# A change to a kernel

A Trainium2 kernel in Tile for eight cores. Each change is traced through the code before it is run; then its result is given, and at the end why.

## The inputs

From the reference program:

~~~python
kernel_name = 'mk_vit_tower_d1_tok_img1024_r4_d50052'
~~~

The reference program's inputs, by name, type and shape, before any split over the cores:

~~~text
x: bfloat16 [16, 256, 256, 1]
L0_tok_Wa: bfloat16 [1024, 1]
L0_tok_ba: bfloat16 [1]
L0_tok_Wd1: bfloat16 [3072, 3]
L0_tok_bd1: bfloat16 [3]
L0_tok_Wd2: bfloat16 [12288, 3]
L0_tok_bd2: bfloat16 [3]
L0_tok_Wd3: bfloat16 [49152, 3]
L0_tok_bd3: bfloat16 [3]
L0_attn_Wq: bfloat16 [256, 256]
L0_attn_bq: bfloat16 [256]
L0_attn_Wk: bfloat16 [256, 256]
L0_attn_bk: bfloat16 [256]
L0_attn_Wv: bfloat16 [256, 256]
L0_attn_bv: bfloat16 [256]
L0_ffn_w1: bfloat16 [1024, 256]
L0_ffn_b1: bfloat16 [1024]
L0_ffn_w2: bfloat16 [256, 1024]
L0_ffn_b2: bfloat16 [256]
~~~

## The kernel

This version passes the check below.

~~~python
import math
import numpy as np
import ml_dtypes
import concourse.tile as tile
import concourse.bass as bass
from concourse import mybir
from concourse.libnrt import PhysicalAddress
from concourse.replica_groups import logical_to_physical_core_id, get_dma_mask_from_physical
BF = mybir.dt.bfloat16
F16 = mybir.dt.float16
F32 = mybir.dt.float32
U16 = mybir.dt.uint16
I32 = mybir.dt.int32
DLIM = 1e20
ALU = mybir.AluOpType
ACTF = mybir.ActivationFunctionType
AX = mybir.AxisListType
EPS = 1e-5
def input_shard_spec():
    return {"x": (("core_a", "core_b", "hbm"), None, None, None)}
def _tables():
    cols = {}
    parts = []
    off = 0
    def add(name, a):
        nonlocal off
        full = np.zeros((128, a.shape[1]), np.float32)
        full[: a.shape[0]] = a
        cols[name] = (off, a.shape[1])
        parts.append(full)
        off += a.shape[1]
    p = np.arange(128)
    add("ident", np.eye(128))
    m2 = np.zeros((128, 128))
    m2[p, p // 2] = 1
    m2[p, 64 + p // 2] = np.where(p % 2 == 0, 1, -1)
    add("m2", m2)
    m3 = np.zeros((128, 128))
    m3[p, p // 4] = 1
    m3[p, 32 + p // 4] = np.where(p % 4 < 2, 1, -1)
    add("m3", m3)
    add("g2", (p[:, None] % 64 == np.arange(64)[None]).astype(np.float32))
    add("g3", ((p[:, None] % 32 == np.arange(32)[None]) & (p[:, None] < 64)).astype(np.float32))
    add("r1", np.full((128, 1), 0.5))
    add("r2", np.stack([0.25 * (p // 64 == i) for i in range(2)], 1))
    add("r3c", np.stack([0.125 * (p // 32 == i) for i in range(2)], 1))
    split = off
    add("i4", np.eye(128) / 4)
    add("ni4", -np.eye(128) / 4)
    add("s2", m2.T / 16)
    add("ns2", -m2.T / 16)
    add("r3", m3.T / 64)
    add("nr3", -m3.T / 64)
    bk = np.zeros((128, 2, 16))
    for ot in range(2):
        bk[p, ot, 8 * ot + p // 16] = 1
    add("bk", bk.reshape(128, 32))
    bfa = np.concatenate(parts, 1).astype(ml_dtypes.bfloat16)
    sel = np.zeros((128, 4, 7))
    sel[64:, 0, 0] = 1
    sel[:64, 1, 1] = 1
    sel[64:, 1, 2] = 1
    sel[:32, 2, 6] = 1
    sel[32:64, 2, 3] = 1
    sel[:32, 3, 4] = 1
    sel[32:64, 3, 5] = 1
    lnp = np.full((128, 2), -1e30)
    for pp in range(128):
        for s in range(2):
            t = 2 * pp + s
            n = t if t < 64 else (63 - (t - 192) if t >= 192 else 0)
            if n > 0:
                lnp[pp, s] = math.log(n)
    par = np.stack([(p % 32 < 16), (p % 32 >= 16)], 1).astype(np.float32)
    f = np.concatenate([sel.reshape(128, 28), lnp, par, np.minimum(lnp, 0)], 1).astype(np.float32)
    fo = {"sel": (0, 28), "lnp": (28, 2), "par": (30, 2), "lnp0": (32, 2)}
    wm = np.where(np.abs(p[:, None] // 32 - np.arange(256)[None] // 64) <= 1, 0.0, -1e30).astype(ml_dtypes.bfloat16)
    return bfa, cols, split, f, fo, wm
class Sched:
    LAT = 0.13
    def __init__(self, slots):
        self.ops = []
        self.w = {}
        self.r = {}
        self.slots = slots
        self.avail = {}
    def have(self, key, t):
        self.avail[key] = t
    def op(self, engs, fn, r=(), w=(), ps=(), bonus=0.0, name=""):
        k = len(self.ops)
        deps = set()
        t0 = 0.0
        for x in r:
            if x in self.w:
                deps.update(self.w[x])
            elif x in self.avail:
                t0 = max(t0, self.avail[x])
            else:
                raise KeyError(x)
            self.r.setdefault(x, set()).add(k)
        for x in w:
            deps.update(self.r.get(x, ()))
            deps.update(self.w.get(x, ()))
            self.w[x] = {k}
            self.r[x] = set()
        deps.discard(k)
        self.ops.append(dict(engs=engs, fn=fn, deps=deps, t0=t0, ps=ps, bonus=bonus, name=name))
        return k
    def run(self, free, dummy, dummy_cost, dummy_until):
        ops = self.ops
        n = len(ops)
        succ = [[] for _ in ops]
        for k, o in enumerate(ops):
            for d in o["deps"]:
                succ[d].append(k)
        pr = [0.0] * n
        for k in range(n - 1, -1, -1):
            c = min(ops[k]["engs"].values())
            pr[k] = c + max([pr[j] + self.LAT for j in succ[k]], default=0.0)
        prio = [pr[k] + ops[k]["bonus"] for k in range(n)]
        fin = [None] * n
        eng_of = [None] * n
        left = {}
        for k, o in enumerate(ops):
            for p in o["ps"]:
                left[p] = left.get(p, 0) + 1
        slot_free = {s: 0.0 for s in self.slots}
        order = []
        todo = set(range(n))
        def ready(k, e):
            o = ops[k]
            t = o["t0"]
            for d in o["deps"]:
                if fin[d] is None:
                    return None
                t = max(t, fin[d] + (0.0 if e == "T" and eng_of[d] == "T" else self.LAT))
            for p in o["ps"]:
                if p.slot is None:
                    c = [slot_free[s] for s in p.allowed if slot_free[s] is not None]
                    if not c:
                        return None
                    t = max(t, min(c))
            return t
        while todo:
            cand = []
            for k in todo:
                for e, c in ops[k]["engs"].items():
                    t = ready(k, e)
                    if t is not None:
                        cand.append((max(t, free[e]), e, k, c))
            if not cand:
                raise RuntimeError("stuck: " + str([ops[k]["name"] for k in sorted(todo)][:20]))
            best = {}
            for st, e, k, c in cand:
                if k not in best or st + c < best[k]:
                    best[k] = st + c
            cand = [x for x in cand if x[0] + x[3] <= best[x[2]] + 0.05]
            tmin = min(x[0] for x in cand)
            now = [x for x in cand if x[0] <= tmin + 1e-9]
            now.sort(key=lambda x: (-prio[x[2]], x[0] + x[3]))
            st, e, k, c = now[0]
            alt = [x for x in cand if x[1] == e and prio[x[2]] > prio[k] + 0.3 and x[0] < st + 0.4 * c]
            if alt:
                alt.sort(key=lambda x: (x[0], -prio[x[2]]))
                st, e, k, c = alt[0]
            if e == "T" and st < dummy_until:
                while free["T"] + dummy_cost <= st - 0.02:
                    order.append(("dummy", "T"))
                    free["T"] += dummy_cost
            for p in ops[k]["ps"]:
                if p.slot is None:
                    c_ = [(slot_free[s], s) for s in p.allowed if slot_free[s] is not None]
                    p.slot = min(c_)[1]
                    slot_free[p.slot] = None
            fin[k] = st + c
            eng_of[k] = e
            free[e] = st + c
            for p in ops[k]["ps"]:
                left[p] -= 1
                p.last = max(p.last, fin[k])
                if left[p] == 0:
                    slot_free[p.slot] = p.last + self.LAT
            todo.discard(k)
            order.append((k, e))
        for k, e in order:
            if k == "dummy":
                dummy()
            else:
                ops[k]["fn"](e)
        return max(f for f in fin)
class Direct:
    def op(self, engs, fn, r=(), w=(), ps=(), bonus=0.0, name=""):
        for p in ps:
            if p.slot is None:
                p.slot = p.allowed[0]
        fn(next(iter(engs)))
class PS:
    def __init__(self, allowed):
        self.allowed = allowed
        self.slot = None
        self.last = 0.0
        self.tile = None
def kernel(tc, ins, outs):
    nc = tc.nc
    out = outs[0]
    x = ins["x"]
    g = lambda k: ins["L0_" + k]
    POOL, SP, ACT = mybir.EngineType.Pool, mybir.EngineType.SP, mybir.EngineType.Activation
    V, S, P, T = nc.vector, nc.scalar, nc.gpsimd, nc.tensor
    bfa, cols, split, ff, fo, wm = _tables()
    wm_d = nc.inline_tensor(wm)
    tab_d = nc.inline_tensor(bfa)
    tabf_d = nc.inline_tensor(ff)
    with tc.sbuf_pool(name="c", bufs=1) as cp, tc.psum_pool(name="pp", bufs=1) as pp, \
            tc.manual_schedule(engines={mybir.EngineType.PE, ACT, mybir.EngineType.DVE, POOL}):
        ct = lambda shape, dt, name: cp.tile(shape, dt, name=name)
        ct2 = lambda shape, dt, name: [cp.tile(shape, dt, name=f"{name}{k}") for k in range(2)]
        SLOTS = {"sp0": 2, "sp1": 2, "pv0": 1, "sm0": 1, "sm1": 1}
        sch = Sched(list(SLOTS))
        op = sch.op
        def psv(p, shape, dt=F32):
            if p.tile is None:
                nb = SLOTS[p.slot]
                p.tile = pp.tile([128, 512 * nb], F32, tag=p.slot, name=p.slot)
            v = p.tile[:]
            n = 1
            for s_ in shape[1:]:
                n *= s_
            if dt != F32:
                v = v.bitcast(dt)
            v = v[0:shape[0], 0:n]
            if len(shape) > 2:
                names = "abcd"[: len(shape) - 1]
                kw = {names[i]: shape[1 + i] for i in range(len(names))}
                v = v.rearrange("p (" + " ".join(names) + ") -> p " + " ".join(names), **kw)
            return v
        def copy(e, o, i):
            if e == "S":
                S.copy(out=o, in_=i)
            elif e == "V":
                V.tensor_copy(out=o, in_=i)
            else:
                P.tensor_copy(out=o, in_=i)
        def scopy(e, o, i, k):
            if e == "S":
                S.activation(o, i, ACTF.Copy, scale=k)
            else:
                (V if e == "V" else P).tensor_scalar(out=o, in0=i, scalar1=k, scalar2=None, op0=ALU.mult)
        EN = {"V": V, "P": P}
        TOK = ("sm0", "sm1", "pv0")
        BIG = ("sp0", "sp1")
        SM = ("sm0", "sm1")
        xt = ct([128, 2, 2, 256], BF, "xt")
        tab = ct([128, bfa.shape[1]], BF, "tab")
        tabf = ct([128, ff.shape[1]], F32, "tabf")
        wd3 = ct([128, 3, 384], BF, "wd3")
        wd2 = ct([128, 2, 192], BF, "wd2")
        wd1 = ct([128, 2, 96], BF, "wd1")
        wa = ct([128, 32], BF, "wa")
        biasb = ct([128, 2, 12], BF, "biasb")
        wqkv = ct([128, 3, 2, 256], BF, "wqkv")
        w1s = ct([128, 8, 256], BF, "w1s")
        w2s = ct([128, 2, 1024], BF, "w2s")
        bkr = ct([2, 128], BF, "bkr")
        bpad = ct([128, 1536], BF, "bpad")
        b2r = ct([128, 256], BF, "b2r")
        b2b = ct([128, 256], F16, "b2b")
        epsb = ct([128, 1], F32, "epsb")
        warm = ct([128, 512], BF, "warm")
        c256 = ct([128, 128], BF, "c256")
        c025 = ct([128, 256], BF, "c025")
        onesb = ct([128, 128], BF, "onesb")
        ones1 = ct([128, 128], F32, "ones1")
        t3 = ct([128, 2, 128], BF, "t3")
        nc.sync.dma_start(out=xt[:, 0], in_=x[0].rearrange("(p s) c o -> p s (c o)", p=128))
        nc.scalar.dma_start(out=xt[:, 1], in_=x[1].rearrange("(p s) c o -> p s (c o)", p=128))
        nc.sync.dma_start(out=wd3[:], in_=g("tok_Wd3").rearrange("(t p c) k -> p t (c k)", t=3, p=128))
        nc.scalar.dma_start(out=tab[:, 0:split], in_=tab_d[:, 0:split])
        S.preload_act_table_set("natural_log_exp_and_others")
        V.memset(warm[:], 0.0)
        V.memset(t3[:], 0.0)
        P.memset(wd2[0:64, 0, :], 0.0)
        P.memset(wd1[0:32, 0, :], 0.0)
        P.memset(wd1[64:128], 0.0)
        P.memset(wa[32:64], 0.0)
        P.memset(wa[64:128], 0.0)
        P.memset(biasb[:], 0.0)
        P.memset(biasb[0:1, :, 11:12], -1e30)
        nc.sync.dma_start(out=wd2[64:128, 0, :], in_=g("tok_Wd2")[0:4096].rearrange("(p c) k -> p (c k)", p=64))
        nc.sync.dma_start(out=wd2[:, 1, :], in_=g("tok_Wd2")[4096:].rearrange("(p c) k -> p (c k)", p=128))
        nc.scalar.dma_start(out=wd1[32:64, 0, :], in_=g("tok_Wd1")[0:1024].rearrange("(p c) k -> p (c k)", p=32))
        nc.scalar.dma_start(out=wd1[0:64, 1, :], in_=g("tok_Wd1")[1024:].rearrange("(p c) k -> p (c k)", p=64))
        nc.scalar.dma_start(out=wa[0:32], in_=g("tok_Wa").rearrange("(p c) k -> p (c k)", p=32))
        for k, sl in (("bd3", (0, 3)), ("bd2", (3, 6)), ("bd1", (6, 9)), ("ba", (9, 10))):
            nc.gpsimd.dma_start(out=biasb[0:1, :, sl[0]:sl[1]], in_=g("tok_" + k)[None, None, :].broadcast_to([1, 2, sl[1] - sl[0]]))
        nc.gpsimd.dma_start(out=tabf[:], in_=tabf_d[:])
        P.memset(ones1[:], 1.0)
        P.memset(epsb[:], EPS)
        P.memset(bpad[:].bitcast(F32), 0.0)
        for i, k in enumerate("qkv"):
            nc.sync.dma_start(out=wqkv[:, i], in_=g("attn_W" + k).rearrange("(t p) e -> p t e", p=128))
        nc.sync.dma_start(out=tab[:, split:], in_=tab_d[:, split:])
        nc.sync.dma_start(out=w2s[:], in_=g("ffn_w2").rearrange("(t p) e -> p t e", p=128))
        nc.sync.dma_start(out=w1s[:], in_=g("ffn_w1").rearrange("(t p) e -> p t e", p=128))
        nc.sync.dma_start(out=bkr[:], in_=g("attn_bk").rearrange("(t p) -> t p", p=128))
        nc.sync.dma_start(out=bpad[0:1, 0:256], in_=g("attn_bq")[None, :])
        nc.sync.dma_start(out=bpad[0:1, 256:512], in_=g("attn_bv")[None, :])
        nc.sync.dma_start(out=bpad[0:1, 512:1536], in_=g("ffn_b1")[None, :])
        nc.sync.dma_start(out=b2r[:], in_=g("ffn_b2")[None, :].broadcast_to([128, 256]))
        P.memset(c025[:], 0.25)
        P.memset(onesb[:], 1.0)
        P.memset(c256[:], 256.0)
        for k, t in dict(x0=2.4, x1=2.9, wd3=3.9, tab=4.2, wd2=4.7, wd1=5.5, wa=6.5, biasb=5.2, tabf=5.5, wq=5.2, wk=6.1, wv=6.5, tab2=7.4,
                         w2s=9.0, w1s=10.6, bkr=11.0, bpad=11.6, b2r=12.0).items():
            sch.have(k, t)
        c = lambda n: tab[:, cols[n][0]:cols[n][0] + cols[n][1]]
        cf = lambda n: tabf[:, fo[n][0]:fo[n][0] + fo[n][1]]
        ident = c("ident")
        dm = pp.tile([128, 512], F32, tag="dm", name="dm")
        def dummy():
            T.matmul(dm[:], warm[:, 0:128], warm[:], start=True, stop=True)
        for k in range(9):
            dummy()
        rr = ct([128, 2, 2, 256], BF, "rr")
        c1 = ct([128, 2, 4, 128], BF, "c1")
        t2 = ct([128, 2, 2, 64], BF, "t2")
        c2 = ct([128, 2, 2, 64], BF, "c2")
        c3 = ct([128, 2, 128], BF, "c3")
        t3v = t3[:, :, 0:64].rearrange("p t (i c) -> p t i c", i=2)
        a1 = c1[:, :, 0]
        AS = (ALU.add, ALU.subtract)
        def tt(e, o, a, b, f):
            EN[e].tensor_tensor(out=o, in0=a, in1=b, op=f)
        B0 = 40.0
        for i in range(2):
            for k in range(2):
                op({"V": 0.2}, lambda e, i=i, k=k: tt(e, rr[:, i, k], xt[:, i, 0], xt[:, i, 1], AS[k]), r=[f"x{i}"], w=[f"rr{i}{k}"], bonus=B0)
            op({"V": 0.335}, lambda e, i=i: tt(e, c1[:, i, 0:2], rr[:, i, :, 0::2], rr[:, i, :, 1::2], ALU.add),
               r=[f"rr{i}0", f"rr{i}1"], w=[f"c1a{i}"], bonus=B0 + 1)
            op({"V": 0.335}, lambda e, i=i: tt(e, c1[:, i, 2:4], rr[:, i, :, 0::2], rr[:, i, :, 1::2], ALU.subtract),
               r=[f"rr{i}0", f"rr{i}1"], w=[f"c1b{i}"], bonus=B0)
        for k in range(2):
            op({"V": 0.2}, lambda e, k=k: tt(e, t2[:, k], a1[:, :, 0::2], a1[:, :, 1::2], AS[k]), r=["c1a0", "c1a1"], w=[f"t2{k}"], bonus=B0 + 1)
        for k in range(2):
            op({"V": 0.135}, lambda e, k=k: tt(e, t3v[:, k], t2[:, 0, :, 0::2], t2[:, 0, :, 1::2], AS[k]), r=["t20"], w=[f"t3{k}"], bonus=B0 + 1)
        p23 = PS(TOK)
        p2 = lambda: psv(p23, [128, 512])[:, 0:256]
        p3 = lambda: psv(p23, [128, 512])[:, 256:512]
        op({"T": 0.22}, lambda e: (T.matmul(p2(), c("m2"), t2[:], start=True, stop=True),
                                   T.matmul(p3(), c("m3"), t3[:], start=True, stop=True)),
           r=["t20", "t21", "t30", "t31", "tab"], w=["p23"], ps=[p23], bonus=B0)
        op({"S": 0.27, "V": 0.33}, lambda e: copy(e, c2[:].rearrange("p t i c -> p (t i c)"), p2()), r=["p23"], w=["c2"], ps=[p23], bonus=B0)
        op({"S": 0.27, "V": 0.33}, lambda e: copy(e, c3[:].rearrange("p t c -> p (t c)"), p3()), r=["p23"], w=["c3"], ps=[p23], bonus=B0)
        wT = ct([128, 3, 2, 256], BF, "wT")
        w1T = ct([128, 2, 1024], BF, "w1T")
        w2T = ct([128, 8, 256], BF, "w2T")
        colb = ct([128, 2], F32, "colb")
        bkd = ct([128, 2, 16], BF, "bkd")
        w2q = ct([128, 8, 256], F16, "w2q")
        w2t = ct([128, 8, 256], BF, "w2t")
        w2c = ct([128, 8, 256], BF, "w2c")
        ptq = PS(BIG)
        for i in range(3):
            def f(e, i=i):
                pq = psv(ptq, [128, 3, 2, 256], BF)
                for et in range(2):
                    for ot in range(2):
                        T.transpose(pq[:, i, et, ot * 128:(ot + 1) * 128], wqkv[:, i, ot, et * 128:(et + 1) * 128], ident)
            op({"T": 0.22}, f, r=["w" + "qkv"[i], "tab"], w=[f"ptq{i}"], ps=[ptq], bonus=20)
        op({"S": 0.48, "V": 0.6}, lambda e: scopy(e, wT[:, 0], psv(ptq, [128, 3, 2, 256], BF)[:, 0], 0.25), r=["ptq0", "ptq1", "ptq2"], w=["wT0"], ps=[ptq], bonus=12)
        for i in (1, 2):
            op({"S": 0.48, "V": 0.6}, lambda e, i=i: copy(e, wT[:, i], psv(ptq, [128, 3, 2, 256], BF)[:, i]), r=["ptq0", "ptq1", "ptq2"], w=[f"wT{i}"], ps=[ptq], bonus=12)
        ptw2 = PS(BIG)
        for hf in range(2):
            def f(e, hf=hf):
                pq = psv(ptw2, [128, 8, 256], BF)
                for k in range(4 * hf, 4 * hf + 4):
                    for dt_ in range(2):
                        T.transpose(pq[:, k, dt_ * 128:(dt_ + 1) * 128], w2s[:, dt_, k * 128:(k + 1) * 128], ident)
            op({"T": 0.43}, f, r=["w2s", "tab"], w=[f"ptw2{hf}"], ps=[ptw2], bonus=18)
        for hf in range(2):
            r = slice(4 * hf, 4 * hf + 4)
            op({"S": 0.9, "V": 1.13}, lambda e, r=r: scopy(e, w2T[:, r], psv(ptw2, [128, 8, 256], BF)[:, r], 256.0),
               r=[f"ptw2{hf}"], w=[f"w2T{hf}"], ps=[ptw2], bonus=10)
        for k in range(4):
            r = slice(2 * k, 2 * k + 2)
            op({"V": 0.2}, lambda e, r=r: V.tensor_single_scalar(out=w2t[:, r].bitcast(U16), in_=w2T[:, r].bitcast(U16), scalar=0x7F80, op=ALU.bitwise_and),
               r=[f"w2T{k // 2}"], w=[f"w2t{k}"], bonus=3)
            op({"V": 0.2, "P": 0.55}, lambda e, r=r: EN[e].tensor_scalar(out=w2t[:, r], in0=w2t[:, r], scalar1=24.0, scalar2=96.0, op0=ALU.mult, op1=ALU.max),
               r=[f"w2t{k}"], w=[f"w2tt{k}"], bonus=3)
            for h_ in range(2):
                r1 = slice(2 * k + h_, 2 * k + h_ + 1)
                op({"V": 0.2, "P": 0.63}, lambda e, r=r1: tt(e, w2c[:, r], w2T[:, r], w2t[:, r], ALU.add), r=[f"w2tt{k}", f"w2T{k // 2}"], w=[f"w2c{k}{h_}"], bonus=3)
                op({"V": 0.2, "P": 0.63}, lambda e, r=r1: tt(e, w2q[:, r], w2c[:, r], w2t[:, r], ALU.subtract), r=[f"w2c{k}{h_}", f"w2tt{k}"], w=[f"w2q{2 * k + h_}"], bonus=3)
        for et in range(2):
            ptw1 = PS(BIG + SM)
            def f(e, et=et, ptw1=ptw1):
                pq = psv(ptw1, [128, 1024], BF)
                for k in range(8):
                    T.transpose(pq[:, k * 128:(k + 1) * 128], w1s[:, k, et * 128:(et + 1) * 128], ident)
            op({"T": 0.43}, f, r=["w1s", "tab"], w=[f"ptw1{et}"], ps=[ptw1], bonus=12)
            op({"S": 0.9, "V": 1.13}, lambda e, et=et, ptw1=ptw1: scopy(e, w1T[:, et], psv(ptw1, [128, 1024], BF), 256.0), r=[f"ptw1{et}"], w=[f"w1T{et}"], ps=[ptw1], bonus=5)
        pbk = PS(TOK)
        op({"T": 0.05}, lambda e: T.transpose(psv(pbk, [128, 2], BF), bkr[:], tab[0:2, 0:2]), r=["bkr", "tab"], w=["pbk"], ps=[pbk], bonus=10)
        op({"S": 0.06, "V": 0.07}, lambda e: copy(e, colb[:], psv(pbk, [128, 2], BF)), r=["pbk"], w=["colb"], ps=[pbk], bonus=10)
        op({"P": 0.2, "V": 0.1}, lambda e: tt(e, bkd[:], c("bk").rearrange("p (t h) -> p t h", t=2), colb[:][:, :, None].broadcast_to([128, 2, 16]), ALU.mult),
           r=["colb", "tab2"], w=["bkd"], bonus=10)
        op({"V": 0.13, "P": 0.35}, lambda e: copy(e, b2b[:], b2r[:]), r=["b2r"], w=["b2b"])
        mk1 = ct([128, 2, 128, 3], BF, "mk1")
        mk2 = ct([128, 64, 3], BF, "mk2")
        mk3 = ct([128, 32, 3], BF, "mk3")
        mk4 = ct([128, 32], BF, "mk4")
        for i in range(2):
            g1 = PS(TOK)
            def f(e, i=i, g1=g1):
                for t in range(3):
                    T.matmul(psv(g1, [128, 128, 3]), c1[:, i, 1 + t, :], wd3[:, t, :], start=t == 0, stop=t == 2)
            op({"T": 0.48}, f, r=[f"c1a{i}", f"c1b{i}", "wd3"], w=[f"g1{i}"], ps=[g1], bonus=B0)
            op({"V": 0.47}, lambda e, i=i, g1=g1: tt(e, mk1[:, i], psv(g1, [128, 128, 3]), ident[:, :, None].broadcast_to([128, 128, 3]), ALU.mult),
               r=[f"g1{i}", "tab"], w=[f"mk1{i}"], ps=[g1], bonus=B0)
        g23 = PS(TOK)
        gv = lambda: psv(g23, [128, 320])
        g2 = lambda: gv()[:, 0:192].rearrange("p (n k) -> p n k", k=3)
        g3 = lambda: gv()[:, 192:288].rearrange("p (n k) -> p n k", k=3)
        g4 = lambda: gv()[:, 288:320]
        def f(e):
            for t in range(2):
                T.matmul(g2(), c2[:, t].rearrange("p i c -> p (i c)"), wd2[:, t, :], start=t == 0, stop=t == 1)
            for t in range(2):
                T.matmul(g3(), c3[:, t], wd1[:, t], start=t == 0, stop=t == 1)
            T.matmul(g4(), c3[:, 0], wa[:], start=True, stop=True)
        op({"T": 0.27}, f, r=["c2", "c3", "wd2", "wd1", "wa"], w=["g23"], ps=[g23], bonus=B0)
        op({"V": 0.27}, lambda e: tt(e, mk2[:], g2(), c("g2")[:, :, None].broadcast_to([128, 64, 3]), ALU.mult), r=["g23", "tab"], w=["mk2"], ps=[g23], bonus=B0)
        op({"V": 0.17}, lambda e: tt(e, mk3[:], g3(), c("g3")[:, :, None].broadcast_to([128, 32, 3]), ALU.mult), r=["g23", "tab"], w=["mk3"], ps=[g23], bonus=B0)
        op({"V": 0.1}, lambda e: tt(e, mk4[:], g4(), c("g3"), ALU.mult), r=["g23", "tab"], w=["mk4"], ps=[g23], bonus=B0)
        o1 = PS(TOK)
        o1v = lambda: psv(o1, [128, 2, 12])
        def f(e):
            T.matmul(o1v(), warm[:, 0:128], biasb[:], start=True, stop=False)
            for i in range(2):
                for k in range(3):
                    T.matmul(o1v()[:, i, k:k + 1], mk1[:, i, :, k], c("r1"), start=False, stop=False)
            for k in range(3):
                T.matmul(o1v()[0:64, :, 3 + k], mk2[:, :, k], c("r2"), start=False, stop=False)
            for k in range(4):
                T.matmul(o1v()[0:32, :, 6 + k], mk3[:, :, k] if k < 3 else mk4[:], c("r3c"), start=False, stop=False)
            T.matmul(o1v(), ident, biasb[:], start=False, stop=True)
        op({"T": 0.6}, f, r=["mk10", "mk11", "mk2", "mk3", "mk4", "biasb", "tab"], w=["o1"], ps=[o1], bonus=B0)
        acc = ct([128, 2, 12], F32, "acc")
        op({"V": 0.09}, lambda e: copy(e, acc[:], o1v()), r=["o1"], w=["acc"], ps=[o1], bonus=B0)
        lg = PS(TOK)
        op({"T": 0.15}, lambda e: T.matmul(psv(lg, [128, 2, 12]), ones1[:], acc[:], start=True, stop=True), r=["acc"], w=["lg"], ps=[lg], bonus=B0)
        lg8 = lambda: psv(lg, [128, 8, 3])
        mx = ct([128, 8], F32, "mx")
        ex = ct([128, 8, 3], F32, "ex")
        dn = ct([128, 8], F32, "dn")
        op({"V": 0.09}, lambda e: V.tensor_reduce(out=mx[:], in_=lg8(), axis=AX.X, op=ALU.max), r=["lg"], w=["mx"], ps=[lg], bonus=B0)
        op({"V": 0.09}, lambda e: tt(e, ex[:], lg8(), mx[:][:, :, None].broadcast_to([128, 8, 3]), ALU.subtract), r=["lg", "mx"], w=["ex0"], ps=[lg], bonus=B0)
        op({"S": 0.11}, lambda e: S.activation(ex[:], ex[:], ACTF.Exp), r=["ex0"], w=["ex1"], bonus=B0)
        op({"V": 0.09}, lambda e: V.tensor_reduce(out=dn[:], in_=ex[:], axis=AX.X, op=ALU.add), r=["ex1"], w=["dn0"], bonus=B0)
        op({"V": 0.12}, lambda e: V.reciprocal(out=dn[:], in_=dn[:]), r=["dn0"], w=["dn"], bonus=B0)
        op({"V": 0.09}, lambda e: tt(e, ex[:], ex[:], dn[:][:, :, None].broadcast_to([128, 8, 3]), ALU.mult), r=["dn", "ex1"], w=["ex"], bonus=B0)
        selp = ct([128, 2, 4, 7], F32, "selp")
        sc = ct([128, 2, 4], F32, "sc")
        e12 = ex[:].rearrange("p (i g) k -> p i (g k)", i=2)
        op({"V": 0.13}, lambda e: tt(e, selp[:], e12[:, :, None, 3:10].broadcast_to([128, 2, 4, 7]),
                                     cf("sel").rearrange("p (s k) -> p s k", s=4)[:, None].broadcast_to([128, 2, 4, 7]), ALU.mult),
           r=["ex", "tabf"], w=["selp"], bonus=B0 - 1)
        op({"V": 0.13}, lambda e: V.tensor_reduce(out=sc[:], in_=selp[:], axis=AX.X, op=ALU.add), r=["selp"], w=["sc"], bonus=B0 - 1)
        c1w = ct([128, 2, 3, 128], BF, "c1w")
        c2w = ct([128, 2, 2, 64], BF, "c2w")
        c3w = ct([128, 2, 2, 32], BF, "c3w")
        h1 = ct([128, 2, 2, 256], BF, "h1")
        for i in range(2):
            bi = B0 - 2 - 8 * i
            for t in range(3):
                op({"V": 0.165, "S": 0.3}, lambda e, i=i, t=t: scopy(e, c1w[:, i, t], c1[:, i, 1 + t], e12[:, i, t:t + 1]),
                   r=["ex", f"c1a{i}", f"c1b{i}"], w=[f"c1w{i}{t}"], bonus=bi)
            op({"V": 0.2}, lambda e, i=i: tt(e, c2w[:, i], c2[:, :, i], sc[:, i, 0:2][:, :, None].broadcast_to([128, 2, 64]), ALU.mult),
               r=["sc", "c2"], w=[f"c2w{i}"], bonus=bi)
            op({"V": 0.14}, lambda e, i=i: tt(e, c3w[:, i], c3[:, :, 32 * i:32 * i + 32], sc[:, i, 2:4][:, :, None].broadcast_to([128, 2, 32]), ALU.mult),
               r=["sc", "c3"], w=[f"c3w{i}"], bonus=bi)
            hp = PS(TOK)
            hpv = lambda j, hp=hp: psv(hp, [128, 2, 512 // 2 // j, j])
            b_ = lambda a, n, j: a[:, None, :, None].broadcast_to([128, 2, n, j])
            def f0(e, hp=hp):
                T.matmul(psv(hp, [128, 512]), warm[:, 0:128], warm[:], start=True, stop=False)
            def f1(e, i=i, hpv=hpv):
                hv2 = hpv(2)
                d1 = c1w[:, i, 0][:, :, None].broadcast_to([128, 128, 2])
                T.matmul(hv2[:, 0], c("i4"), d1, start=False, stop=False)
                T.matmul(hv2[:, 1], c("ni4"), d1, start=False, stop=False)
                dv = c1w[:, i, 1][:, None, :].broadcast_to([128, 2, 128])
                T.matmul(hv2[:, :, :, 0], c("i4"), dv, start=False, stop=False)
                T.matmul(hv2[:, :, :, 1], c("ni4"), dv, start=False, stop=False)
                for s in range(2):
                    for j in range(2):
                        T.matmul(hv2[:, s, :, j], c("i4") if s == j else c("ni4"), c1w[:, i, 2], start=False, stop=False)
            def f2(e, i=i, hpv=hpv):
                hv4 = hpv(4)
                T.matmul(hv4[:, :, :, 0:2], c("s2"), b_(c2w[:, i, 1], 64, 2), start=False, stop=False)
                T.matmul(hv4[:, :, :, 2:4], c("ns2"), b_(c2w[:, i, 1], 64, 2), start=False, stop=False)
                T.matmul(hv4, c("s2"), b_(c2w[:, i, 0], 64, 4), start=False, stop=False)
            def f3(e, i=i, hpv=hpv):
                hv8 = hpv(8)
                T.matmul(hv8[:, :, :, 0:4], c("r3"), b_(c3w[:, i, 1], 32, 4), start=False, stop=False)
                T.matmul(hv8[:, :, :, 4:8], c("nr3"), b_(c3w[:, i, 1], 32, 4), start=False, stop=False)
                T.matmul(hv8, c("r3"), b_(c3w[:, i, 0], 32, 8), start=False, stop=True)
            op({"T": 0.21}, f0, r=["ex0"], w=[f"h1p{i}"], ps=[hp], bonus=bi)
            op({"T": 0.64}, f1, r=[f"c1w{i}0", f"c1w{i}1", f"c1w{i}2", "tab2"], w=[f"h1p{i}"], ps=[hp], bonus=bi)
            op({"T": 0.43}, f2, r=[f"c2w{i}", "tab2"], w=[f"h1p{i}"], ps=[hp], bonus=bi)
            op({"T": 0.43}, f3, r=[f"c3w{i}", "tab2"], w=[f"h1p{i}"], ps=[hp], bonus=bi)
            for s in range(2):
                op({"S": 0.27, "V": 0.33}, lambda e, i=i, s=s, hp=hp: copy(e, h1[:, i, s], psv(hp, [128, 2, 256])[:, s]), r=[f"h1p{i}"], w=[f"h1{i}{s}"], ps=[hp], bonus=bi)
        NPB = 4
        pbuf = [ct([128, 2, 640], BF, f"pbuf{k}") for k in range(NPB)]
        vaug = [ct([128, 2, 16, 17], BF, f"vaug{k}") for k in range(2)]
        for k in range(NPB):
            op({"P": 0.56}, lambda e, k=k: P.memset(pbuf[k][:].rearrange("p j c -> p (j c)").bitcast(F32), 0.0), w=[f"pb{k}"], bonus=5)
        for k in range(2):
            op({"P": 0.14}, lambda e, k=k: P.memset(vaug[k][:, :, :, 16:17], 1.0), w=[f"vo{k}"], bonus=5)
        h2 = ct([128, 2, 2, 256], BF, "h2")
        ob = ct([128, 4, 256], BF, "ob")
        xn = ct2([128, 2, 256], BF, "xn")
        xTa = ct2([128, 2, 256], BF, "xTa")
        qT = ct2([128, 2, 2, 128], BF, "qT")
        kA = ct2([128, 2, 256], BF, "kA")
        kB = ct2([128, 2, 256], BF, "kB")
        kXs = [[kA[0], kB[0]], [kA[1], kB[1]]]
        ez = ct2([128, 2, 16], F32, "ez")
        def ln_ops(op, tag, srcs, dsts, dkeys, skeys, bonus):
            ns = len(srcs)
            st = ct([128, ns, 6], F32, "st" + tag)
            mv = ct([128, ns, 2], F32, "mv" + tag)
            rs = ct([128, ns], F32, "rs" + tag)
            for s in range(ns):
                op({"V": 0.335}, lambda e, s=s: V.bn_stats(out=st[:, s], in_=srcs[s]), r=[skeys[s]], w=[f"st{tag}{s}"], bonus=bonus)
            for s in range(ns):
                op({"V": 0.075}, lambda e, s=s: V.bn_aggr(out=mv[:, s], in_=st[:, s]), r=[f"st{tag}{s}"], w=[f"mv{tag}{s}"], bonus=bonus)
            op({"S": 0.19}, lambda e: S.activation(rs[:], mv[:, :, 1], ACTF.Ln, bias=epsb[:]), r=[f"mv{tag}{s}" for s in range(ns)], w=[f"rl{tag}"], bonus=bonus + 2)
            op({"S": 0.1}, lambda e: S.activation(rs[:], rs[:], ACTF.Exp, scale=-0.5), r=[f"rl{tag}"], w=[f"rs{tag}"], bonus=bonus + 2)
            for s in range(ns):
                op({"V": 0.26, "P": 0.45}, lambda e, s=s: EN[e].tensor_scalar(out=dsts[s], in0=srcs[s], scalar1=mv[:, s, 0:1], scalar2=rs[:, s:s + 1], op0=ALU.subtract, op1=ALU.mult),
                   r=[skeys[s], f"rs{tag}", f"mv{tag}{s}"], w=[dkeys[s]], bonus=bonus)
        UB = 5.0
        for i in range(2):
            bi = 4 * UB - 2 * UB * i + 1
            ln_ops(op, f"a{i}", [h1[:, i, s] for s in range(2)], [xn[i][:, s] for s in range(2)], [f"xn{i}{s}" for s in range(2)], [f"h1{i}{s}" for s in range(2)], bi)
            pta = PS(SM)
            for s in range(2):
                def f(e, i=i, s=s, pta=pta):
                    pt = psv(pta, [128, 2, 256], BF)
                    for et in range(2):
                        T.transpose(pt[:, et].rearrange("p (c s j) -> p c s j", c=4, s=2)[:, :, s], xn[i][:, s, et * 128:(et + 1) * 128], ident)
                op({"T": 0.11}, f, r=[f"xn{i}{s}"], w=[f"pta{i}{s}"], ps=[pta], bonus=bi)
            op({"S": 0.48, "V": 0.6}, lambda e, i=i, pta=pta: copy(e, xTa[i][:], psv(pta, [128, 2, 256], BF)), r=[f"pta{i}0", f"pta{i}1"], w=[f"xTa{i}"], ps=[pta], bonus=bi)
            kp = PS(SM)
            def f(e, i=i, kp=kp):
                for ot in range(2):
                    for et in range(2):
                        T.matmul(psv(kp, [128, 2, 256])[:, ot], wT[:, 1, et, ot * 128:(ot + 1) * 128], xTa[i][:, et], start=et == 0, stop=et == 1)
            op({"T": 0.43}, f, r=[f"xTa{i}", "wT1"], w=[f"kp{i}"], ps=[kp], bonus=bi)
            for b in range(2):
                op({"V": 0.66, "S": 0.58}, lambda e, i=i, b=b, kp=kp: scopy(e, kXs[i][b][:], psv(kp, [128, 2, 256]), cf("par")[:, b:b + 1]),
                   r=[f"kp{i}", "tabf"], w=[f"k{b}{i}"], ps=[kp], bonus=bi)
            qp = PS(SM)
            def f(e, i=i, qp=qp):
                xq = xTa[i][:].rearrange("p e (c s j) -> p e s c j", c=4, s=2)
                for ot in range(2):
                    for et in range(2):
                        T.matmul(psv(qp, [128, 2, 256])[:, ot], wT[:, 0, et, ot * 128:(ot + 1) * 128], xq[:, et], start=et == 0, stop=False)
                    T.matmul(psv(qp, [128, 2, 256])[:, ot], bpad[:, ot * 128:(ot + 1) * 128], c025[:], start=False, stop=True)
            op({"T": 0.64}, f, r=[f"xTa{i}", "wT0", "bpad"], w=[f"qp{i}"], ps=[qp], bonus=bi)
            op({"S": 0.48, "V": 0.6}, lambda e, i=i, qp=qp: copy(e, qT[i][:].rearrange("p o s t -> p (o s t)"), psv(qp, [128, 512])), r=[f"qp{i}"], w=[f"qT{i}"], ps=[qp], bonus=bi)
            vp = PS(SM)
            def f(e, i=i, vp=vp):
                for kt in range(2):
                    for et in range(2):
                        T.matmul(psv(vp, [128, 2, 256])[:, kt], xTa[i][:, et, kt * 128:(kt + 1) * 128], wT[:, 2, et, :], start=et == 0, stop=False)
                    T.matmul(psv(vp, [128, 2, 256])[:, kt], onesb[:], bpad[:, 256:512], start=False, stop=True)
            op({"T": 0.64}, f, r=[f"xTa{i}", "wT2", "bpad"], w=[f"vp{i}"], ps=[vp], bonus=bi - 3)
            op({"V": 0.6, "S": 0.5}, lambda e, i=i, vp=vp: copy(e, vaug[i][:, :, :, 0:16], psv(vp, [128, 2, 16, 16])), r=[f"vp{i}", f"vo{i}"], w=[f"va{i}"], ps=[vp], bonus=bi - 3)
            zp = PS(SM)
            def f(e, i=i, zp=zp):
                for s in range(2):
                    for ot in range(2):
                        T.matmul(psv(zp, [128, 2, 16])[:, s], qT[i][:, ot, s], bkd[:, ot], start=ot == 0, stop=ot == 1)
            op({"T": 0.15}, f, r=[f"qT{i}", "bkd"], w=[f"zp{i}"], ps=[zp], bonus=bi - 6)
            for s in range(2):
                op({"S": 0.16}, lambda e, i=i, s=s, zp=zp: S.activation(ez[i][:, s], psv(zp, [128, 2, 16])[:, s], ACTF.Exp, bias=cf("lnp")[:, s:s + 1], scale=-1.0),
                   r=[f"zp{i}", "tabf"], w=[f"ez{i}{s}"], ps=[zp], bonus=bi - 6)
        units = [(0, 0), (0, 1), (1, 0), (1, 1)]
        x2n = ct2([128, 256], BF, "x2n")
        x2T = ct2([128, 2, 128], BF, "x2T")
        hs = ct2([128, 8, 128], BF, "hs")
        tq = ct2([128, 8, 128], BF, "tq")
        cq = ct2([128, 8, 128], BF, "cq")
        hq = ct2([128, 8, 128], F16, "hq")
        o16 = ct2([128, 256], F16, "o16")
        dd = ct2([128, 16], F32, "dd")
        dr = ct2([128, 16], F32, "dr")
        chk = ct([128, 4, 16], F32, "chk")
        flg = ct([128, 4, 16], BF, "flg")
        flag = ct([1, 4], F32, "flag")
        at = ct2([128, 16, 16], BF, "at")
        def post(op, u, i, s, z, pv, pvv, bu, check):
            op({"V": 0.09}, lambda e, i=i, s=s, z=z, pvv=pvv: tt(e, dd[z][:], pvv()[:, :, 16], ez[i][:, s], ALU.add), r=[f"pv{u}", f"ez{i}{s}"], w=[f"dd{z}"], ps=[pv], bonus=bu + 2)
            op({"V": 0.17}, lambda e, z=z: V.reciprocal(out=dr[z][:], in_=dd[z][:]), r=[f"dd{z}"], w=[f"dr{z}"], bonus=bu + 2)
            op({"V": 0.335}, lambda e, z=z, pvv=pvv: tt(e, at[z][:], pvv()[:, :, 0:16], dr[z][:][:, :, None].broadcast_to([128, 16, 16]), ALU.mult),
               r=[f"dr{z}", f"pv{u}"], w=[f"at{z}"], ps=[pv], bonus=bu + 2)
            if check:
                op({"V": 0.09, "P": 0.15}, lambda e, u=u, z=z: tt(e, chk[:, u], dd[z][:], dr[z][:], ALU.add), r=[f"dr{z}", f"dd{z}"], w=[f"chk{u}"], bonus=bu)
            op({"V": 0.2, "P": 0.65}, lambda e, i=i, s=s, z=z: tt(e, h2[:, i, s], h1[:, i, s], at[z][:].rearrange("p h d -> p (h d)"), ALU.add),
               r=[f"at{z}", f"h1{i}{s}"], w=[f"h2{u}"], bonus=bu)
            ln_ops(op, f"b{u}", [h2[:, i, s]], [x2n[z][:]], [f"x2n{z}"], [f"h2{u}"], bu)
            ptb = PS(SM)
            def f(e, z=z, ptb=ptb):
                for et in range(2):
                    T.transpose(psv(ptb, [128, 2, 128], BF)[:, et], x2n[z][:, et * 128:(et + 1) * 128], ident)
            op({"T": 0.11}, f, r=[f"x2n{z}"], w=[f"ptb{u}"], ps=[ptb], bonus=bu)
            op({"S": 0.27, "V": 0.33}, lambda e, z=z, ptb=ptb: copy(e, x2T[z][:], psv(ptb, [128, 2, 128], BF)), r=[f"ptb{u}"], w=[f"x2T{z}"], ps=[ptb], bonus=bu)
            for q4 in range(2):
                hp_ = PS(SM)
                def f(e, q4=q4, z=z, hp_=hp_):
                    hv = psv(hp_, [128, 4, 128])
                    for k in range(4):
                        ht = q4 * 4 + k
                        for et in range(2):
                            T.matmul(hv[:, k], w1T[:, et, ht * 128:(ht + 1) * 128], x2T[z][:, et], start=et == 0, stop=False)
                        T.matmul(hv[:, k], bpad[:, 512 + ht * 128:512 + (ht + 1) * 128], c256[:], start=False, stop=True)
                op({"T": 0.64}, f, r=[f"x2T{z}", "w1T0", "w1T1", "bpad"], w=[f"hp{u}{q4}"], ps=[hp_], bonus=bu)
                r = slice(4 * q4, 4 * q4 + 4)
                def f(e, z=z, r=r, hp_=hp_):
                    if e == "S":
                        S.activation(hs[z][:, r], psv(hp_, [128, 4, 128]), ACTF.Relu)
                    else:
                        V.tensor_scalar(out=hs[z][:, r], in0=psv(hp_, [128, 4, 128]), scalar1=0.0, scalar2=None, op0=ALU.max)
                op({"S": 0.48, "V": 0.6}, f, r=[f"hp{u}{q4}"], w=[f"hs{z}{q4}"], ps=[hp_], bonus=bu)
                op({"V": 0.2}, lambda e, z=z, r=r: V.tensor_single_scalar(out=tq[z][:, r].bitcast(U16), in_=hs[z][:, r].bitcast(U16), scalar=0x7F80, op=ALU.bitwise_and),
                   r=[f"hs{z}{q4}"], w=[f"tm{z}{q4}"], bonus=bu)
                op({"V": 0.2, "P": 0.55}, lambda e, z=z, r=r: EN[e].tensor_scalar(out=tq[z][:, r], in0=tq[z][:, r], scalar1=24.0, scalar2=96.0, op0=ALU.mult, op1=ALU.max),
                   r=[f"tm{z}{q4}"], w=[f"tq{z}{q4}"], bonus=bu)
                op({"V": 0.335, "P": 1.1}, lambda e, z=z, r=r: tt(e, cq[z][:, r], hs[z][:, r], tq[z][:, r], ALU.add), r=[f"hs{z}{q4}", f"tq{z}{q4}"], w=[f"cq{z}{q4}"], bonus=bu)
                op({"V": 0.335, "P": 1.1}, lambda e, z=z, r=r: tt(e, hq[z][:, r], cq[z][:, r], tq[z][:, r], ALU.subtract), r=[f"cq{z}{q4}", f"tq{z}{q4}"], w=[f"hq{z}{q4}"], bonus=bu)
            po = PS(SM)
            for q4 in range(2):
                def f(e, q4=q4, z=z, po=po):
                    for ht in range(4 * q4, 4 * q4 + 4):
                        T.matmul(psv(po, [128, 256]), hq[z][:, ht], w2q[:, ht], start=ht == 0, stop=ht == 7)
                op({"T": 0.43}, f, r=[f"hq{z}{q4}", f"hs{z}1"] + [f"w2q{k}" for k in range(4 * q4, 4 * q4 + 4)], w=[f"po{u}"], ps=[po], bonus=bu)
            op({"V": 0.335}, lambda e, z=z, po=po: V.scalar_tensor_tensor(out=o16[z][:], in0=psv(po, [128, 256]), scalar=2.0 ** -16, in1=b2b[:], op0=ALU.mult, op1=ALU.add),
               r=[f"po{u}", "b2b"], w=[f"o16{z}"], ps=[po], bonus=bu)
            op({"V": 0.2, "P": 0.65}, lambda e, i=i, s=s, u=u, z=z: tt(e, ob[:, u], o16[z][:], h2[:, i, s], ALU.add), r=[f"o16{z}", f"h2{u}"], w=[f"ob{u}"], bonus=bu)
        for u, (i, s) in enumerate(units):
            bu = UB * (3 - u)
            z = u % 2
            pv = PS(("pv0",))
            pvv = lambda pv=pv: psv(pv, [128, 16, 17])
            for b in range(4):
                n = 4 * u + b
                ot, gp = b // 2, b % 2
                sp = PS(BIG)
                def f(e, i=i, s=s, ot=ot, gp=gp, sp=sp):
                    sv = psv(sp, [128, 2, 512])
                    for par in range(2):
                        for kt in range(2):
                            for j in range(2):
                                gi = gp * 2 + j
                                r = slice(32 * gi, 32 * gi + 32)
                                o = (par * 2 + kt) * 96
                                T.matmul(sv[:, j, o:o + 96], kXs[i][par][r, ot, kt * 128:(kt + 1) * 128],
                                         qT[i][r, ot, s, 32 * kt:32 * kt + 96], start=True, stop=True, tile_position=(32 * gi, 0))
                op({"T": 0.35}, f, r=[f"qT{i}", f"k0{i}", f"k1{i}"], w=[f"sp{n}"], ps=[sp], bonus=bu - 0.3 * b + 3)
                pt = pbuf[n % NPB]
                sl = pt[:].rearrange("p j (k c) -> p j k c", k=4)
                op({"S": 0.7}, lambda e, sl=sl, sp=sp: S.activation(sl[:, :, :, 32:128], psv(sp, [128, 2, 512])[:, :, 0:384].rearrange("p j (k c) -> p j k c", k=4), ACTF.Exp),
                   r=[f"sp{n}"], w=[f"pb{n % NPB}"], ps=[sp], bonus=bu - 0.3 * b + 3)
                def f(e, sl=sl):
                    P.memset(sl[0:64, :, 0::2, 96:128], 0.0)
                    P.memset(sl[64:128, :, 1::2, 32:64], 0.0)
                op({"P": 0.28}, f, w=[f"pb{n % NPB}"], bonus=bu + 3)
                def f(e, i=i, ot=ot, gp=gp, pt=pt, pvv=pvv):
                    for j in range(2):
                        for par in range(2):
                            h = 8 * ot + 2 * (gp * 2 + j) + par
                            for kt in range(2):
                                bb = (par * 2 + kt) * 160 + (32 if kt == 0 else 0)
                                T.matmul(pvv()[:, h], pt[:, j, bb:bb + 128], vaug[i][:, kt, h, :], start=kt == 0, stop=kt == 1)
                op({"T": 0.25}, f, r=[f"pb{n % NPB}", f"va{i}"], w=[f"pv{u}"], ps=[pv], bonus=bu + 2)
            post(op, u, i, s, z, pv, pvv, bu + 2, True)
        def flags(k, u0, u1):
            op({"V": 0.09}, lambda e: V.tensor_scalar(out=flg[:, u0:u1], in0=chk[:, u0:u1], scalar1=DLIM, scalar2=None, op0=ALU.is_gt),
               r=[f"chk{u}" for u in range(u0, u1)], w=[f"flg{k}"])
            fp = PS(SM)
            op({"T": 0.06}, lambda e: T.matmul(psv(fp, [1, 16 * (u1 - u0)]), onesb[:, 0:1], flg[:, u0:u1].rearrange("p u h -> p (u h)"), start=True, stop=True), r=[f"flg{k}"], w=[f"fp{k}"], ps=[fp])
            op({"V": 0.09}, lambda e: V.tensor_reduce(out=flag[:, k:k + 1], in_=psv(fp, [1, 16 * (u1 - u0)]), axis=AX.X, op=ALU.add), r=[f"fp{k}"], w=[f"flag{k}"], ps=[fp])
        wmask = ct([128, 256], BF, "wmask")
        nc.gpsimd.dma_start(out=wmask[:], in_=wm_d[:])
        def exact(u0, u1):
            dop = Direct().op
            sx = ct([128, 256], F32, "sx")
            px = ct([128, 256], BF, "px")
            pxt = ct([128, 2, 128], BF, "pxt")
            nz = ct([128, 16], F32, "nz")
            mr = ct([128, 1], F32, "mr")
            ezx = ct([128, 16], F32, "ezx")
            for u in range(u0, u1):
                i, s = units[u]
                z = u % 2
                zp = PS(("sm0",))
                zp.slot = "sm0"
                for ot in range(2):
                    T.matmul(psv(zp, [128, 16]), qT[i][:, ot, s], bkd[:, ot], start=ot == 0, stop=ot == 1)
                V.tensor_scalar(out=nz[:], in0=psv(zp, [128, 16]), scalar1=-1.0, scalar2=None, op0=ALU.mult)
                pv = PS(("pv0",))
                pv.slot = "pv0"
                pvv = lambda pv=pv: psv(pv, [128, 16, 17])
                for h in range(16):
                    ot, gi, par = h // 8, h % 8 // 2, h % 2
                    r = slice(32 * gi, 32 * gi + 32)
                    sp, tp = PS(("sp0",)), PS(("sm1",))
                    sp.slot, tp.slot = "sp0", "sm1"
                    T.matmul(psv(sp, [128, 256]), qT[i][r, ot, s], kXs[i][par][r, ot], start=True, stop=True, tile_position=(32 * gi, 0))
                    V.tensor_tensor(out=sx[:], in0=psv(sp, [128, 256]), in1=wmask[:], op=ALU.add)
                    V.tensor_scalar(out=ezx[:, h:h + 1], in0=nz[:, h:h + 1], scalar1=cf("lnp0")[:, s:s + 1], scalar2=None, op0=ALU.add)
                    V.tensor_reduce(out=mr[:], in_=sx[:], axis=AX.X, op=ALU.max)
                    V.tensor_tensor(out=mr[:], in0=mr[:], in1=ezx[:, h:h + 1], op=ALU.max)
                    V.tensor_scalar(out=mr[:], in0=mr[:], scalar1=-1.0, scalar2=None, op0=ALU.mult)
                    S.activation(px[:], sx[:], ACTF.Exp, bias=mr[:])
                    V.tensor_scalar(out=ezx[:, h:h + 1], in0=nz[:, h:h + 1], scalar1=mr[:], scalar2=cf("lnp")[:, s:s + 1], op0=ALU.add, op1=ALU.add)
                    for kt in range(2):
                        T.transpose(psv(tp, [128, 2, 128], BF)[:, kt], px[:, kt * 128:(kt + 1) * 128], ident)
                    V.tensor_copy(out=pxt[:], in_=psv(tp, [128, 2, 128], BF))
                    for kt in range(2):
                        T.matmul(pvv()[:, h], pxt[:, kt], vaug[i][:, kt, h, :], start=kt == 0, stop=kt == 1)
                S.activation(ez[i][:, s], ezx[:], ACTF.Exp)
                post(dop, u, i, s, z, pv, pvv, 0, False)
        every = ct([128, 32, 256], BF, "every")
        regs = {}
        with tc.collective(replica_groups=[list(range(8))], shared_outs=[every[:]], sems=4) as cc:
            def arms(send, recv):
                for arm in tc.SwitchCoreId([POOL, SP], n=512):
                    rank = arm.logical % 8
                    base = arm.logical - rank
                    dst = PhysicalAddress.from_phys(logical_to_physical_core_id(base, arm.node_id_4), node_id=arm.node_id_4)
                    if rank != 0:
                        mask = get_dma_mask_from_physical(arm.pa.phys, dst.phys)
                        send(lambda u: cc.remote_dma(every[:, 8 * u + rank, :], ob[:, u, :], remote_sem=cc.sems[u],
                                                     pid=dst.pnc, routing_id=dst.rid, dma_engine_mask=mask))
                    else:
                        tot = 0
                        for r in range(1, 8):
                            src = logical_to_physical_core_id(base + r, arm.node_id_4)
                            tot += bin(get_dma_mask_from_physical(src, dst.phys)).count("1")
                        recv(tot)
            def store(u, tot):
                i, s = units[u]
                ov = out[i::2].rearrange("b (p s) c -> p b s c", p=128)[:, :, s]
                cc.wait_inc(cc.sems[u], tot, acquire=[every[:, 8 * u:8 * u + 8, :]])
                nc.sync.dma_start(out=ov[:, 1:], in_=every[:, 8 * u + 1:8 * u + 8, :])
            def early(k, us):
                def f(e):
                    regs[k] = nc.values_load(flag[0:1, k:k + 1].bitcast(I32), engines=[POOL])
                    def send(go):
                        with tc.If(regs[k] == 0):
                            for u in us:
                                go(u)
                    def recv(tot):
                        if k == 0:
                            cc.wait_entry_barrier(synchronizes=[every[:]])
                        for u in us:
                            store(u, tot)
                    arms(send, recv)
                return f
            groups = [(0, 1), (2,), (3,)]
            for k, us in enumerate(groups):
                flags(k, us[0], us[-1] + 1)
                if k < 2:
                    op({"P": 2.0}, early(k, us), r=[f"flag{k}"] + [f"ob{u}" for u in us])
            est = sch.run({"V": 0.6, "S": 2.9, "P": 5.3, "T": 4.5}, dummy, 0.215, 1e9)
            print("schedule estimate", est)
            V.tensor_reduce(out=flag[:, 3:4], in_=flag[:, 0:3], axis=AX.X, op=ALU.add)
            fr = nc.values_load(flag[0:1, 3:4].bitcast(I32), engines=[mybir.EngineType.PE, ACT, mybir.EngineType.DVE, POOL])
            with tc.If(fr != 0, preferred_fallthrough_block=False):
                exact(0, 4)
            def send(go):
                for k, us in enumerate(groups[:2]):
                    with tc.If(regs[k] != 0):
                        for u in us:
                            go(u)
                go(3)
            def recv(tot):
                for i in range(2):
                    nc.sync.dma_start(out=out[i].rearrange("(p s) c -> p s c", p=128), in_=ob[:, 2 * i:2 * i + 2, :])
                store(3, tot)
            arms(send, recv)
~~~

## The check

Each version is built for the chip and then run in the instruction-level simulator with its race detector on. The run must end, and the outputs must be finite and agree with the reference within bounds. A version can fail by a data race, a semaphore race, a deadlock, NaN or inf, wrong values, a read of memory that it has not written, or a refusal by the build. The simulator fills memory that was never written with NaN and refuses most reads of bytes that still belong to an earlier tile. Tile gives a tile its slot at its first write; tiles of one tag take their slots in the order in which the code first writes them, while other ready work may be reordered; a deadlock over slots is found when the kernel is built. The race detector takes semaphore waits and drains, with what follows from them, as order. Queue order serves between TensorE's matmuls and transposes, except in the row-tile case below; on another engine it does not order a compute instruction's write after an earlier compute instruction's read, whatever the distance. It also counts as data races, when nothing orders them, two engines on one PSUM bank and 32-partition quadrant, reads included; two matmuls from different row tiles of one tiling mode into one bank and quadrant; and two Pool instructions in which different Q7 cores both read or both write the same 16 partitions, the cores being counted from each operand's start partition. A wait on an engine's compute instruction covers its earlier compute instructions. Most reads of SBUF or PSUM bytes last written under another tensor's name are refused, padding included.

## Change 1, to the kernel above

~~~diff
--- before.py
+++ after.py
@@ -739,7 +739,7 @@
         regs = {}
         with tc.collective(replica_groups=[list(range(8))], shared_outs=[every[:]], sems=4) as cc:
             def arms(send, recv):
-                for arm in tc.SwitchCoreId([POOL, SP], n=512):
+                for arm in tc.SwitchCoreId([POOL, SP] if recv else [POOL], n=512):
                     rank = arm.logical % 8
                     base = arm.logical - rank
                     dst = PhysicalAddress.from_phys(logical_to_physical_core_id(base, arm.node_id_4), node_id=arm.node_id_4)
@@ -747,7 +747,7 @@
                         mask = get_dma_mask_from_physical(arm.pa.phys, dst.phys)
                         send(lambda u: cc.remote_dma(every[:, 8 * u + rank, :], ob[:, u, :], remote_sem=cc.sems[u],
                                                      pid=dst.pnc, routing_id=dst.rid, dma_engine_mask=mask))
-                    else:
+                    elif recv:
                         tot = 0
                         for r in range(1, 8):
                             src = logical_to_physical_core_id(base + r, arm.node_id_4)
@@ -775,22 +775,20 @@
             groups = [(0, 1), (2,), (3,)]
             for k, us in enumerate(groups):
                 flags(k, us[0], us[-1] + 1)
-                if k < 2:
-                    op({"P": 2.0}, early(k, us), r=[f"flag{k}"] + [f"ob{u}" for u in us])
+                op({"P": 1.5}, early(k, us), r=[f"flag{k}"] + ([f"ob{u}" for u in us] if k < 2 else []))
             est = sch.run({"V": 0.6, "S": 2.9, "P": 5.3, "T": 4.5}, dummy, 0.215, 1e9)
             print("schedule estimate", est)
             V.tensor_reduce(out=flag[:, 3:4], in_=flag[:, 0:3], axis=AX.X, op=ALU.add)
             fr = nc.values_load(flag[0:1, 3:4].bitcast(I32), engines=[mybir.EngineType.PE, ACT, mybir.EngineType.DVE, POOL])
             with tc.If(fr != 0, preferred_fallthrough_block=False):
                 exact(0, 4)
-            def send(go):
-                for k, us in enumerate(groups[:2]):
-                    with tc.If(regs[k] != 0):
-                        for u in us:
-                            go(u)
-                go(3)
-            def recv(tot):
-                for i in range(2):
-                    nc.sync.dma_start(out=out[i].rearrange("(p s) c -> p s c", p=128), in_=ob[:, 2 * i:2 * i + 2, :])
-                store(3, tot)
-            arms(send, recv)
+                def send(go):
+                    for k, us in enumerate(groups):
+                        with tc.If(regs[k] != 0):
+                            for u in us:
+                                go(u)
+                arms(send, None)
+            for arm in tc.SwitchCoreId([SP], n=512):
+                if arm.logical % 8 == 0:
+                    for i in range(2):
+                        nc.sync.dma_start(out=out[i].rearrange("(p s) c -> p s c", p=128), in_=ob[:, 2 * i:2 * i + 2, :])
~~~

### Trace

1. The diff, in order.
 - `arms`: the switch covers `[POOL, SP]` when `recv` is given, otherwise `[POOL]`.
 - The rank-0 branch becomes `elif recv`, so `arms(send, None)` emits nothing for rank 0.
 - The early op is now built for all three groups, with cost 1.5. It reads `flag{k}`, plus the `ob` keys only for k < 2.
 - The resend of unflagged groups moves inside `tc.If(fr != 0)`, and group 2 joins the `regs[k] != 0` test. The unconditional `go(3)` and the late `store(3, tot)` go.
 - Rank 0's own copy of `ob` to `out` gets an SP-only switch.
 - Touched: `ob`, `every`, `flag`, `regs`, `cc.sems[0..3]`, `out`. No new PSUM tag, tile or shape.

2. `arms` with `recv=None`. Rank 0 has an empty arm, and ranks 1 to 7 run `send` on POOL. POOL issued `cc.remote_dma` before as well. The outer `If` is evaluated on `engines=[PE, ACT, DVE, POOL]`, so a POOL-only switch within it has the branch register on its engine. SP is outside that `If`, and nothing for SP is emitted inside it. This closes on the `engines=` list.

3. Semaphore counts. Does each unit go out exactly once per sender?
 - Group 0: `early` sends units 0 and 1 if `regs[0] == 0`. The late path sends them if `fr != 0` and `regs[0] != 0`.
 - `fr` is the sum of three flags, each a count that is at least 0. So `regs[k] != 0` implies `fr != 0`.
 - Groups 1 and 2 follow the same split, and `regs[2]` now exists because `early(2)` sets it.
 - Each sender therefore adds its mask's count to `cc.sems[u]` once, and rank 0 waits for `tot`, the sum over ranks 1 to 7. Each unit has its own semaphore. The counts agree.

4. SP order on rank 0. `store(3, tot)` now stands in `early(2)`, and the own-copy follows after it.
 - Could a wait on `sems[3]` block what the sender needs? Senders are other cores' POOL queues.
 - Rank 0's `exact` runs on PE, ACT and DVE, and the changed lines give it no SP work.
 - If some rank needs `exact`, its late send still arrives and satisfies the wait. No cycle shows.

5. Own-copy: `in_=ob[:, 2 * i:2 * i + 2, :]` is emitted after `sch.run` and after `exact`, so every write of `ob` comes earlier in the code. Tile orders the DMA behind those writes. It closes on code position.

6. The dependency of the third early op. `[f"ob{u}" for u in us] if k < 2 else []` gives k = 2 only `r=["flag2"]`. Its body nevertheless contains `go(3)`, which is `cc.remote_dma(every[:, 24 + rank, :], ob[:, 3, :], ...)`. Who writes `ob[:, 3]`, and is that emitted earlier?
 - The writer is the last op in `post` for u = 3: `tt(e, ob[:, u], o16[z][:], h2[:, i, s], ALU.add)` with `w=["ob3"]`.
 - `Sched.op` forms edges from the listed keys only. `Sched.run` calls `ops[k]["fn"](e)` in its own `order`. Tile sees instructions in that order, so a read emitted first cannot wait on a write emitted later; it only makes the write wait for the read.
 - No key connects `early(2)` with `ob3`, so the position depends on the estimates.

7. Estimates from the end of `pv3`, with LAT 0.13 per edge.
 - Flag path: dd 0.09, dr 0.17, chk 0.09, flg 0.09, matmul 0.06, reduce 0.09. That is 0.59 plus six edges of 0.13, so `early(2)` is ready near 1.4, plus contention on V.
 - Data path: dd 0.09, dr 0.17, at 0.335, h2 0.2, bn_stats 0.335, bn_aggr 0.075, Ln 0.19, Exp 0.1, x2n 0.26, transpose 0.11, copy 0.27, matmul 0.64, relu 0.48, and 0.2, 0.2, 0.335, 0.335 for the quantizer. The second half adds more, then po 0.43, o16 0.335 and ob 0.2. This is about 5.3 plus some 19 edges of 0.13, near 7.7.
 - The gap is roughly 6 units, against Pool work of at most 1.1 per item and 1.5 for another early op.

8. Could low priority hold `early(2)` back past `ob3`? Its priority is only 1.5 and the flag ops carry `bonus` 0, against 2 for the unit-3 post ops.
 - `run` takes the candidates with the earliest start, `now = [x for x in cand if x[0] <= tmin + 1e-9]`. Priority decides only ties, or an alternative starting within `0.4 * c` of the chosen start.
 - The data chain leaves V while Ln and Exp run on S (0.29 plus edges), during the transpose and during the 0.64 matmul. `flg` at 0.09 enters such a gap, since its alternative window is just 0.036.
 - On P, `early(1)` can take 1.5 when `ob2` is ready. Its alternative window against `early(2)` is 0.6, but needs a priority 0.3 higher. A 1.5 block still leaves `early(2)` well before `ob3`, whose last ops cannot be candidates until the quantizer and `po` are placed.
 - So the fitted order is `early(2)` before `ob3`, and no constraint forbids it.

9. Machine view of that order. In the ordinary case `regs[2] == 0`, so ranks 1 to 7 take the `If` and send `ob[:, 3, :]`, 512 bytes in each of 128 partitions.
 - `ob` is one tile with slices 0 to 3, and its earlier writes cover slices 0 to 2 at most.
 - It is never memset, `cp` has `bufs=1`, and the name is unique. So slice 3 holds bytes that no instruction has written.
 - Tile then holds the later `ob3` write behind that read, so the read stays ordered but empty of data. It is not a race.
 - Rank 0 would store those bytes through `every[:, 25:32, :]` to `out`.
 - The later correct `ob3` is not resent, because the late send needs `regs[2] != 0`.

10. The entry barrier, briefly. `wait_entry_barrier` is emitted only at k = 0, and `early(2)` has no edge to `early(0)` either. Unit 1's data path ends about 8 after its `pv`, while unit 3's four 0.7 exps follow unit 2's, so the order is probably 0 first, but not certain. This is secondary.

11. Weighing. Counts, the switch engines and the own-copy close. The dropped `ob3` key lets the send be emitted before its source is produced, and the estimates put it there by several units. The expected first failure is a read of never-written `ob[:, 3]`, which the simulator has filled with NaN. NaN in the output is the same fault seen later.

Verdict before the run: it reads memory that it has not written, or goes out of bounds (chance of passing: 10 in 100).

### Result

The version read memory that it had not written, or went out of bounds.

~~~text
concourse.bass_interp.WorkerFailure: Worker process crashed during simulation: 3 (exit code 1), 4 (exit code 1)
Worker 3 raised RuntimeError: Attempt to read data for sbuf tensor ob_212 (id: 62) accessed memory that's uninitialized
(The other workers' errors are in this exception's `raised`, and on stderr.)
~~~

## Trying a fix

Steps 6 and 9 found this fault. The uninitialized `ob_212` that worker 3 reports is `ob`, whose slice 3 `early(2)` sends with no edge from key `ob3`. Restoring that key for k = 2 is the whole repair; nothing else orders the op behind unit 3.

~~~diff
--- before.py
+++ after.py
@@ -776,5 +776,5 @@
             for k, us in enumerate(groups):
                 flags(k, us[0], us[-1] + 1)
-                op({"P": 1.5}, early(k, us), r=[f"flag{k}"] + ([f"ob{u}" for u in us] if k < 2 else []))
+                op({"P": 1.5}, early(k, us), r=[f"flag{k}"] + [f"ob{u}" for u in us])
             est = sch.run({"V": 0.6, "S": 2.9, "P": 5.3, "T": 4.5}, dummy, 0.215, 1e9)
             print("schedule estimate", est)
~~~

With `ob3` among its keys, `early(2)` is emitted after the add that writes `ob[:, 3]`, so the send waits for that write and `early(0)` with the entry barrier very likely stands first. Each unit still goes out once per sender, and no space is added. The open risk is the Pool-only switch nested in `tc.If(fr != 0)`, with its empty rank-0 arm, which the first fault may have hidden. Chance of passing: 78 in 100.

The patched version passed the check.

The run confirms that adding `ob3` to the keys of `early(2)` cures the fault: the send is now emitted behind its writer. "Restoring that key" is inexact: before change 1 there was no `early(2)`, and unit 3 was sent after `sch.run`. The patched version was not run on a chip. "nothing else orders the op behind unit 3" is too wide: `flag2` already orders it behind `chk3`, though not behind `ob3`. The patch gives up no sound overlap. Sending unit 3 after `sch.run` would also do, but takes back part of the change.

## Why change 1 failed

`Sched.op` builds dependencies solely from the listed keys, and Tile tracks accesses in the order in which `Sched.run` emits them, so a read is ordered behind only those writes that are emitted before it. Before the change, the early ops listed their `ob` keys, and `go(3)` stood after `sch.run`. A chip would be harmed too: by the code, rank 0 would store stale SBUF bytes as unit 3 of seven cores.

The trace in hindsight. Step 6 decided it, and step 7 gave the order. False words: step 1's "The resend of unflagged groups" should say flagged, since the late path sends the groups with `regs[k] != 0`. Step 8's bonus of 2 for the unit-3 `post` ops is 4 for `dd`, `dr`, `at`, Ln and Exp. Step 4 stands: `cc.wait_inc` itself executes nothing and holds no engine, but the store that reads the acquired `every` slices waits for the count, and the Trainium skill's page "DMA: Bandwidth & Descriptors" places a DMA's semaphore wait on the issuing sequencer, here SP. Step 7's flag path sums to 0.59, but it has seven edges up to `early(2)`, not six: `flag2` ends at 0.59 + 6 × 0.13 = 1.37 and `early(2)` is ready at 1.50, which leaves the order as it was. Counted the same way, its data path has twenty edges, which gives 5.29 + 20 × 0.13 = 7.89 before the second half is added. Both totals rest on the scheduler's cost estimates, and step 8 on a hand guess at the scheduler. Step 11 calls the `ob3` key dropped, but it was never listed: the early ops were built only for k < 2. The failing run settles that doubt: the read came before the write. The patched version's pass shows that the Pool-only switch inside `tc.If(fr != 0)` builds, but not that a flagged case ran through it. Step 10's barrier order stays open: neither run prints the order.

To carry over. When an operation in a hand-built scheduler takes on a new read, a send's source included, check that its keys order it, directly or through other operations, behind the writer of every buffer its body reads, where that writer is itself an operation of the scheduler, because that scheduler, and Tile after it, can only honour a producer that is emitted first.
